# A change to a kernel

A Trainium2 kernel in Tile for eight cores. Each change is traced through the code before it is run; then its result is given, and at the end why.

## The inputs

From the reference program:

~~~python
kernel_name = 'mk_adaln_d1_jaxref_r4_2e6611'
~~~

The reference program's inputs, by name, type and shape, before any split over the cores:

~~~text
L0_attn_x: bfloat16 [16, 512, 256]
L0_attn_qkv_w: bfloat16 [768, 256]
L0_attn_qkv_b: bfloat16 [768]
L0_attn_proj_w: bfloat16 [256, 256]
L0_attn_proj_b: bfloat16 [256]
L0_ffn_gate_kernel: bfloat16 [256, 16]
L0_ffn_gate_bias: bfloat16 [16]
L0_ffn_w_gate: bfloat16 [16, 256, 128]
L0_ffn_w_up: bfloat16 [16, 256, 128]
L0_ffn_w_down: bfloat16 [16, 128, 256]
L0_ffn_sw_gate: bfloat16 [256, 256]
L0_ffn_sw_up: bfloat16 [256, 256]
L0_ffn_sw_down: bfloat16 [256, 256]
L0_c: bfloat16 [16, 256]
L0_wmod: bfloat16 [256, 1536]
~~~

## The kernel

This version passes the check below.

~~~python
from collections import deque
import ml_dtypes
import numpy as np
import concourse.tile as tile
from concourse import bass, mybir
FP = mybir.dt.float32
BF = mybir.dt.bfloat16
AF = mybir.ActivationFunctionType
ALU = mybir.AluOpType
AX = mybir.AxisListType
C = 256
NB = 2
N = 512
H = 16
E = 16
Q = 256
EPS = 1e-5
CHUNKS = [(0, 0, 2), (0, 2, 2), (1, 0, 2), (1, 2, 2)]
REACH = 70.0
SLACK = 60.0
RATE = 2.3
WAIT = 2.5
BG = 3
def input_shard_spec():
    ax = ("core_a", "core_b", "hbm")
    return {"L0_attn_x": (ax, None, None), "L0_c": (ax, None)}
def _consts():
    p = np.arange(128)
    d = p % 16
    inv = 1.0 / (10000.0 ** ((d // 2) * 2 / 16.0))
    ang = np.arange(N)[None, :] * inv[:, None]
    cos = np.cos(ang)
    sin = np.sin(ang) * np.where(d % 2 == 0, -1.0, 1.0)[:, None]
    mask = np.stack([p % 32 < 16, p % 32 >= 16, p % 32 == 16, p % 32 == 0], 1).astype(np.float32)
    tri = np.zeros((4, 4), np.float32)
    for g in range(4):
        for j in range(4):
            tri[g, j] = 1.0 if j < g else 0.0
    tri = np.broadcast_to(tri.reshape(1, 16), (128, 16))
    tof = (p[:, None] % 16 // 8 == np.arange(2)[None, :]).astype(np.float32)
    off = (p % 8 + N).astype(np.float32)[:, None]
    z = np.zeros((128, 248))
    z[p, 120 + p // 16] = 1.0
    place = np.zeros((2, 128, 128))
    for kk in range(128):
        c, h = divmod(kk, 16)
        for o in range(2):
            place[o, kk, 16 * (h % 8) + c + 8 * o] = 1.0
    blk = p[:, None] // 16 == np.arange(8)[None, :]
    f32 = np.concatenate([mask, tri, tof, off], 1).astype(np.float32)
    bf = np.concatenate([cos, sin, np.eye(128), z, place[0], place[1], blk], 1).astype(ml_dtypes.bfloat16)
    return np.ascontiguousarray(f32), np.ascontiguousarray(bf)
class K:
    def __init__(self, tc, ins, outs):
        self.tc, self.nc, self.ins, self.outs = tc, tc.nc, ins, outs
    def load(self):
        nc, w, ins = self.nc, self.wp, self.ins
        f32c, bfc = _consts()
        cf = nc.inline_tensor(f32c, name="cf32")
        cb = nc.inline_tensor(bfc, name="cbf16")
        self.x = w.tile([128, NB, 4, C], BF, name="x")
        self.qw = self.sp.tile([128, 6, C], BF, name="qw")
        self.wm = self.sp.tile([128, 2, 1536], BF, name="wm")
        self.cb = w.tile([128, 2 * N + 640], BF, name="cbt")
        self.cf = w.tile([128, 23], FP, name="cft")
        self.c = self.sp.tile([2, C], BF, name="c")
        self.brow = self.sp.tile([10, 128], BF, name="brow")
        self.pw = self.sp.tile([128, 2, C], BF, name="pw")
        x = ins["L0_attn_x"]
        wm = ins["L0_wmod"].rearrange("(k p) n -> p k n", p=128)
        qw = ins["L0_attn_qkv_w"].rearrange("(t p) c -> p t c", p=128)
        warm = w.tile([128, 1], FP, name="warm")
        nc.vector.memset(warm[:], 0.0)
        nc.scalar.activation(warm[:], warm[:], AF.Exp)
        nc.sync.dma_start(out=self.x[:, 0], in_=x[0].rearrange("(t p) c -> p t c", p=128))
        nc.scalar.dma_start(out=self.c[:], in_=ins["L0_c"][:, :])
        nc.scalar.dma_start(out=self.cb[:, 2 * N:2 * N + 128], in_=cb[:, 2 * N:2 * N + 128])
        nc.sync.dma_start(out=self.wm[:, :, 0:512], in_=wm[:, :, 0:512])
        nc.scalar.dma_start(out=self.brow[0:6, :], in_=ins["L0_attn_qkv_b"].rearrange("(t p) -> t p", p=128))
        nc.sync.dma_start(out=self.qw[:], in_=qw)
        nc.scalar.dma_start(out=self.brow[6:8, :], in_=ins["L0_attn_proj_b"].rearrange("(t p) -> t p", p=128))
        nc.gpsimd.dma_start(out=self.cf[:], in_=cf[:, :])
        nc.gpsimd.dma_start(out=self.cb[:, 2 * N + 128:], in_=cb[:, 2 * N + 128:])
        nc.sync.dma_start(out=self.cb[:, 0:2 * N], in_=cb[:, 0:2 * N])
        nc.sync.dma_start(out=self.x[:, 1], in_=x[1].rearrange("(t p) c -> p t c", p=128))
        nc.sync.dma_start(out=self.wm[:, :, 512:1536], in_=wm[:, :, 512:1536])
        nc.sync.dma_start(out=self.pw[:], in_=ins["L0_attn_proj_w"].rearrange("(t p) c -> p t c", p=128))
        self.gk = w.tile([128, 2, E], BF, name="gk")
        nc.sync.dma_start(out=self.gk[:], in_=ins["L0_ffn_gate_kernel"].rearrange("(k p) e -> p k e", p=128))
        self.gbias = w.tile([128, E], BF, name="gbias")
        nc.sync.dma_start(out=self.gbias[:], in_=ins["L0_ffn_gate_bias"].rearrange("(o e) -> o e", o=1).to_broadcast([128, E]))
        self.wg = w.tile([128, 2, 18, 128], BF, name="wg")
        self.wu = w.tile([128, 2, 18, 128], BF, name="wu")
        self.wd = w.tile([128, 18, C], BF, name="wd")
        nc.sync.dma_start(out=self.wg[:, :, 16:18], in_=ins["L0_ffn_sw_gate"].rearrange("(k p) (s m) -> p k s m", p=128, s=2))
        nc.sync.dma_start(out=self.wu[:, :, 16:18], in_=ins["L0_ffn_sw_up"].rearrange("(k p) (s m) -> p k s m", p=128, s=2))
        nc.sync.dma_start(out=self.wd[:, 16:18], in_=ins["L0_ffn_sw_down"].rearrange("(s p) h -> p s h", p=128))
        for k in range(2):
            nc.sync.dma_start(out=self.wg[:, k, 0:16], in_=ins["L0_ffn_w_gate"][:, k * 128:(k + 1) * 128, :].rearrange("e p m -> p e m"))
            nc.sync.dma_start(out=self.wu[:, k, 0:16], in_=ins["L0_ffn_w_up"][:, k * 128:(k + 1) * 128, :].rearrange("e p m -> p e m"))
        nc.sync.dma_start(out=self.wd[:, 0:16], in_=ins["L0_ffn_w_down"].rearrange("e p h -> p e h"))
        self.cos = self.cb[:, 0:N]
        self.sin = self.cb[:, N:2 * N]
        self.ident = self.cb[:, 2 * N:2 * N + 128]
        self.par = self.cf[:, 0:2]
        self.one = self.cf[:, 2:4]
        self.tri = self.cf[:, 4:20]
        self.t_of = self.cf[:, 20:22]
        self.off = self.cf[:, 22:23]
        self.band = self.cb[:, 2 * N + 128:2 * N + 376]
        self.place = self.cb[:, 2 * N + 376:2 * N + 632].rearrange("p (o m) -> p o m", o=2)
        self.blk = self.cb[:, 2 * N + 632:2 * N + 640]
        self.half = w.tile([128, 4], FP, name="half")
        nc.vector.memset(self.half[:], -0.5)
    def psum(self, shape, dt, tag, name):
        tag = "gu" if tag == "m" else tag
        return self.pp.tile(shape, dt, name=name, tag=tag, bufs={"s": 4, "o": 1, "gu": 2, "y": 1}[tag])
    def modulation(self):
        nc, w = self.nc, self.wp
        th = self.sp.tile([2, C], FP, name="cth")
        cs = self.sp.tile([2, C], FP, name="cs")
        nc.scalar.activation(th[:], self.c[:], AF.Tanh, scale=0.5)
        nc.vector.scalar_tensor_tensor(th[:], th[:], 1.0, self.c[:], ALU.add, ALU.mult)
        nc.vector.tensor_scalar(cs[:], th[:], 0.5, None, ALU.mult)
        sp = self.sp.tile([2, 3, C], BF, name="csp")
        r = self.sp.tile([2, C], FP, name="csr")
        nc.vector.tensor_copy(sp[:, 0], cs[:])
        nc.vector.tensor_tensor(r[:], cs[:], sp[:, 0], ALU.subtract)
        nc.vector.tensor_copy(sp[:, 1], r[:])
        nc.vector.tensor_tensor(sp[:, 2], r[:], sp[:, 1], ALU.subtract)
        ps = self.psum([128, 2, 3, 2], BF, "m", "cT")
        for k in range(2):
            for s in range(3):
                nc.tensor.transpose(ps[:, k, s, :], sp[:, s, k * 128:(k + 1) * 128], self.ident[0:2, 0:2])
        cT = self.sp.tile([128, 2, 6], BF, name="cTs")
        nc.vector.tensor_copy(cT[:], ps[:].rearrange("p k s b -> p k (s b)"))
        self.mod = w.tile([128, 12, 2], FP, name="mod")
        for part, (lo, hi) in enumerate(((0, 4), (4, 12))):
            mp = self.psum([128, hi - lo, 6], FP, "m", "modp")
            for j in range(lo, hi):
                for k in range(2):
                    nc.tensor.matmul(mp[:, j - lo], lhsT=self.wm[:, k, j * 128:(j + 1) * 128], rhs=cT[:, k], start=(k == 0), stop=(k == 1))
            nc.vector.tensor_reduce(self.mod[:, lo:hi], mp[:].rearrange("p j (s b) -> p j b s", b=2), AX.X, ALU.add)
            if part == 0:
                nc.vector.tensor_scalar(self.mod[:, 2:4], self.mod[:, 2:4], 1.0, None, ALU.add)
        nc.vector.tensor_scalar(self.mod[:, 8:10], self.mod[:, 8:10], 1.0, None, ALU.add)
        self.gm = {}
        for nm, j in (("a", 4), ("b", 10)):
            sg = w.tile([128, 2, 2], FP, name="sg" + nm)
            ab = w.tile([128, 2, 2], FP, name="ab" + nm)
            g = w.tile([128, 2, 2], BF, name="g" + nm)
            m = self.mod[:, j:j + 2]
            nc.vector.tensor_scalar(sg[:], m, 0.0, 2.0, ALU.is_ge, ALU.mult)
            nc.vector.tensor_scalar(ab[:], m, -1.0, None, ALU.mult)
            nc.vector.tensor_tensor(ab[:], ab[:], m, ALU.max)
            nc.vector.tensor_scalar(ab[:], ab[:], 0.25, None, ALU.max)
            nc.vector.scalar_tensor_tensor(g[:], sg[:], -1.0, ab[:], ALU.add, ALU.mult)
            self.gm[nm] = g
    def bcast_gates(self):
        nc, w = self.nc, self.wp
        self.gbc = {}
        for nm in ("a", "b"):
            t = w.tile([128, NB, C], FP, name="gbc" + nm)
            for b in range(NB):
                ps = self.psum([128, C], FP, "m", "gbp")
                for k in range(2):
                    nc.tensor.matmul(ps[:, k * 128:(k + 1) * 128], lhsT=self.gm[nm][:, k, b:b + 1].to_broadcast([128, 128]), rhs=self.ident, start=(k == 0), stop=True, skip_group_check=True)
                nc.vector.tensor_copy(t[:, b], ps[:])
                yield
            self.gbc[nm] = t
        pwT = self.sp.tile([128, 2, C], BF, name="pwT")
        ps = self.psum([128, 2, C], BF, "m", "pwp")
        for t in range(2):
            for k in range(2):
                nc.tensor.transpose(ps[:, k, t * 128:(t + 1) * 128], self.pw[:, t, k * 128:(k + 1) * 128], self.ident)
        nc.vector.tensor_copy(pwT[:], ps[:])
        yield
        self.pwg = w.tile([128, NB, 2, C], BF, name="pwg")
        for b in range(NB):
            for k in range(2):
                nc.gpsimd.tensor_tensor(self.pwg[:, b, k], pwT[:, k], self.gbc["a"][:, b], ALU.mult)
        yield
        ps = self.psum([128, C], FP, "m", "pbp")
        for k in range(2):
            nc.tensor.matmul(ps[:], lhsT=self.bcol[:, 4 + k:5 + k].to_broadcast([128, 128]), rhs=pwT[:, k], start=(k == 0), stop=False, skip_group_check=True)
        for k in range(2):
            nc.tensor.matmul(ps[:, k * 128:(k + 1) * 128], lhsT=self.bcol[:, 6 + k:7 + k].to_broadcast([128, 128]), rhs=self.ident, start=False, stop=(k == 1), skip_group_check=True)
        self.xb = w.tile([128, NB, 4, C], FP, name="xb")
        bb = self.sp.tile([128, NB, C], FP, name="bb")
        for b in range(NB):
            nc.vector.tensor_tensor(bb[:, b], ps[:], self.gbc["a"][:, b], ALU.mult)
        yield
        for b in range(NB):
            for t in range(4):
                nc.gpsimd.tensor_tensor(self.xb[:, b, t], self.x[:, b, t], bb[:, b], ALU.add)
                yield
    def weights(self):
        nc, w = self.nc, self.wp
        bs = self.sp.tile([12, 128], BF, name="bsw")
        nc.vector.tensor_copy(bs[0:8], self.brow[0:8])
        ps = self.psum([128, 8], BF, "m", "bp")
        nc.tensor.transpose(ps[:], bs[0:8], self.ident[0:8, 0:8])
        self.bcol = w.tile([128, 8], BF, name="bcol")
        nc.vector.tensor_copy(self.bcol[:], ps[:])
        sw = self.sp.tile([4, 128], BF, name="bsw2")
        sv = sw[:].rearrange("a (i two) -> a i two", two=2)
        bv = self.brow[0:4].rearrange("a (i two) -> a i two", two=2)
        nc.vector.tensor_copy(sv[:, :, 0], bv[:, :, 1])
        nc.vector.tensor_copy(sv[:, :, 1], bv[:, :, 0])
        ps2 = self.psum([128, 4], BF, "m", "bp2")
        nc.tensor.transpose(ps2[:], sw[:], self.ident[0:4, 0:4])
        self.bq = w.tile([128, 2, 4], FP, name="bq")
        nc.vector.tensor_copy(self.bq[:, 0], ps[:, 0:4])
        nc.vector.tensor_copy(self.bq[:, 1], ps2[:])
        self.wT = self.sp.tile([128, 2, 768], BF, name="wT")
        self.wR = self.sp.tile([128, 2, 512], BF, name="wR")
        for k in range(2):
            p = self.psum([128, 768], BF, "s", "wtp")
            for t in range(6):
                nc.tensor.transpose(p[:, t * 128:(t + 1) * 128], self.qw[:, t, k * 128:(k + 1) * 128], self.ident)
            nc.vector.tensor_copy(self.wT[:, k], p[:])
            src = self.wT[:, k, 0:512].rearrange("p (i two) -> p i two", two=2)
            dst = self.wR[:, k].rearrange("p (i two) -> p i two", two=2)
            nc.scalar.copy(dst[:, :, 0], src[:, :, 1])
            nc.scalar.copy(dst[:, :, 1], src[:, :, 0])
        nc.gpsimd.tensor_scalar(self.wd[:, 16:18], self.wd[:, 16:18], 0.5, None, ALU.mult)
        self.gb5 = w.tile([128, E], FP, name="gb5")
        nc.vector.tensor_scalar(self.gb5[:], self.gbias[:], 0.5, None, ALU.add)
    def ln_tiles(self, src, n, tag):
        nc, r = self.nc, self.rp
        st = r.tile([128, n, 6], FP, name="st" + tag)
        mv = r.tile([128, n, 2], FP, name="mv" + tag)
        ve = r.tile([128, n], FP, name="ve" + tag)
        rs = r.tile([128, n], FP, name="rs" + tag)
        for i in range(n):
            nc.vector.bn_stats(st[:, i], src(i))
        for i in range(n):
            nc.vector.bn_aggr(mv[:, i], st[:, i])
        nc.vector.tensor_scalar(ve[:], mv[:, :, 1], EPS, None, ALU.add)
        nc.gpsimd.tensor_tensor(rs[:], ve[:], self.half[:, 0:n], ALU.pow)
        return mv, rs
    def ln_steps(self, src, n, tag):
        nc, r = self.nc, self.rp
        st = r.tile([128, n, 6], FP, name="st" + tag)
        mv = r.tile([128, n, 2], FP, name="mv" + tag)
        ve = r.tile([128, n], FP, name="ve" + tag)
        rs = r.tile([128, n], FP, name="rs" + tag)
        for i in range(n):
            nc.vector.bn_stats(st[:, i], src(i))
            yield
        for i in range(n):
            nc.vector.bn_aggr(mv[:, i], st[:, i])
            yield
        nc.vector.tensor_scalar(ve[:], mv[:, :, 1], EPS, None, ALU.add)
        nc.gpsimd.tensor_tensor(rs[:], ve[:], self.half[:, 0:n], ALU.pow)
        return mv, rs
    def norm1(self, b):
        nc, r = self.nc, self.rp
        mv, rs = self.ln_tiles(lambda i: self.x[:, b, i], 4, "1")
        xh = r.tile([128, 4, C], BF, name="xh")
        for i in range(4):
            nc.vector.tensor_scalar(xh[:, i], self.x[:, b, i], mv[:, i, 0:1], rs[:, i:i + 1], ALU.subtract, ALU.mult)
        return xh
    def qkv(self, b, xh, ramp):
        nc, r = self.nc, self.rp
        big = "s" if ramp else "gu"
        hT = r.tile([128, 2, N], BF, name="hT")
        for k in range(2):
            ps = self.psum([128, N], BF, big, "htp")
            for i in range(4):
                nc.tensor.transpose(ps[:, i * 128:(i + 1) * 128], xh[:, i, k * 128:(k + 1) * 128], self.ident)
            if ramp:
                nc.scalar.activation(hT[:, k], ps[:], AF.Identity, scale=self.mod[:, 2 + k, b:b + 1], bias=self.mod[:, k, b:b + 1])
            else:
                nc.vector.tensor_scalar(hT[:, k], ps[:], self.mod[:, 2 + k, b:b + 1], self.mod[:, k, b:b + 1], ALU.mult, ALU.add)
        yield
        kp, qp, kk = self.kp[b], self.qp[b], self.kk
        va = self.va[b]
        nc.gpsimd.memset(va[:, :, :, 16:17], 1.0)
        qc, sqq = {}, {}
        def rope(t, dst, comp, sq, is_k):
            pa = self.psum([128, N], FP, big, "qa")
            pb = self.psum([128, N], FP, big, "qb")
            for k in range(2):
                nc.tensor.matmul(pa[:], lhsT=self.wT[:, k, t * 128:(t + 1) * 128], rhs=hT[:, k], start=(k == 0), stop=(k == 1))
            for k in range(2):
                nc.tensor.matmul(pb[:], lhsT=self.wR[:, k, t * 128:(t + 1) * 128], rhs=hT[:, k], start=(k == 0), stop=(k == 1))
            t1 = r.tile([128, N], FP, name="t1")
            t2 = r.tile([128, N], FP, name="t2")
            nc.vector.scalar_tensor_tensor(t1[:], pa[:], self.bq[:, 0, t:t + 1], self.cos, ALU.add, ALU.mult)
            nc.vector.scalar_tensor_tensor(t2[:], pb[:], self.bq[:, 1, t:t + 1], self.sin, ALU.add, ALU.mult)
            yield
            nc.gpsimd.tensor_tensor(comp, t1[:], t2[:], ALU.add)
            if ramp:
                nc.scalar.activation(sq, comp, AF.Square)
            else:
                yield
                nc.gpsimd.tensor_tensor(sq, comp, comp, ALU.mult)
            for par in range(2):
                if not is_k:
                    nc.vector.tensor_scalar(dst[:, par, t % 2], comp, self.par[:, par:par + 1], None, ALU.mult)
                elif ramp:
                    nc.scalar.activation(dst[:, par, t % 2], comp, AF.Identity, scale=self.par[:, par:par + 1], bias=self.one[:, par:par + 1])
                else:
                    nc.vector.tensor_scalar(dst[:, par, t % 2], comp, self.par[:, par:par + 1], self.one[:, par:par + 1], ALU.mult, ALU.add)
            yield
        def values():
            for i2 in range(2):
                p = self.psum([128, 2, C], FP, big, "vp")
                for i in range(2):
                    for k in range(2):
                        nc.tensor.matmul(p[:, i], lhsT=hT[:, k, (i2 * 2 + i) * 128:(i2 * 2 + i + 1) * 128], rhs=self.wT[:, k, 512:768], start=(k == 0 and i == 0), stop=(k == 1), skip_group_check=True)
                src = p[:].rearrange("p i (h d) -> p i h d", d=16)
                if ramp:
                    nc.scalar.copy(va[:, i2 * 2:i2 * 2 + 2, :, 0:16], src)
                else:
                    nc.vector.tensor_copy(va[:, i2 * 2:i2 * 2 + 2, :, 0:16], src)
                yield
        self.values = values
        def chain(ts):
            for t in ts:
                yield from rope(2 + t, kp, kk[:, 1 + 2 * t], kk[:, 4 * t], True)
            if ramp:
                for t in ts:
                    qc[t] = r.tile([128, N], BF, name="qc")
                    sqq[t] = r.tile([128, N], BF, name="sqq")
                    yield from rope(t, qp, qc[t][:], sqq[t][:], False)
            if not ramp:
                for _ in range(5):
                    yield
            nk = self.psum([128, 64], FP, "m", "nk")
            for t in ts:
                sq8 = kk[:, 4 * t].rearrange("p (n c) -> p c n", c=8)
                for c in range(8):
                    z = 120 - 16 * c - 8 * t
                    nc.tensor.matmul(nk[:], lhsT=self.band[:, z:z + 128], rhs=sq8[:, c], start=(t == ts[0] and c == 0), stop=(t == ts[-1] and c == 7))
            top = r.tile([128, 8], FP, name="top")
            ix = r.tile([128, 8], mybir.dt.uint16, name="ix")
            nc.vector.max(top[:], nk[:])
            nc.vector.max_index(ix[:], top[:], nk[:])
            tb = r.tile([128, 1], BF, name="tb")
            nc.vector.tensor_copy(tb[:], top[:, 4:5])
            ixt = r.tile([128, 2, 4], BF, name="ixt")
            nc.vector.tensor_tensor(ixt[:], ix[:, 0:4].unsqueeze(1).to_broadcast([128, 2, 4]), self.t_of.unsqueeze(2).to_broadcast([128, 2, 4]), ALU.mult)
            yield
            yield
            ip = self.psum([128, 2, 2], FP, "m", "ip")
            ixv = ixt[:].rearrange("p t (c o) -> p t c o", o=2)
            for o in range(2):
                nc.tensor.matmul(ip[:], lhsT=self.place[:, o], rhs=ixv[:, :, :, o], start=(o == 0), stop=(o == 1))
            iu = r.tile([128, 2, 4], mybir.dt.uint16, name="iu")
            nc.vector.tensor_scalar(iu[:].rearrange("p t (a c) -> p t a c", a=2), ip[:].unsqueeze(2).to_broadcast([128, 2, 2, 2]), 8.0, self.off, ALU.mult, ALU.add)
            kr = self.psum([128, 128], FP, "m", "kr")
            nc.tensor.matmul(kr[:], lhsT=tb[:].to_broadcast([128, 128]), rhs=self.ident, start=True, stop=True)
            kn = r.tile([128, H], FP, name="kn")
            nc.vector.tensor_reduce(kn[:], kr[:].rearrange("p (c h) -> p h c", c=8), AX.X, ALU.max)
            kt = {}
            for t in ts:
                kt[t] = r.tile([128, 36], BF, name=f"kt{t}")
                nc.gpsimd.indirect_copy(kt[t][:], kk[:, 2 * t:2 * t + 3].rearrange("p a n -> p (a n)"), iu[:, t, 0:3], i_know_this_is_slow=True)
            yield
            if not ramp:
                for t in ts:
                    qc[t] = r.tile([128, N], BF, name="qc")
                    sqq[t] = r.tile([128, N], BF, name="sqq")
                    yield from rope(t, qp, qc[t][:], sqq[t][:], False)
            yield "gathered"
            kb = {}
            for t in ts:
                kb[t] = r.tile([128, 8, 32], BF, name="kb")
                nc.vector.tensor_tensor(kb[t][:], kt[t][:, 0:32].unsqueeze(1).to_broadcast([128, 8, 32]), self.blk.unsqueeze(2).to_broadcast([128, 8, 32]), ALU.mult)
            yield
            yield
            nt_ = len(ts)
            mc = r.tile([128, 4, 8 * nt_], BF, name="mc", padded_shape=[128, 4, H])
            for u, t in enumerate(ts):
                for i2 in range(2):
                    p = self.psum([128, 2, 256], FP, big, "tp")
                    for i in range(2):
                        q0 = (2 * i2 + i) * 128
                        nc.tensor.matmul(p[:, i], lhsT=qc[t][:, q0:q0 + 128], rhs=kb[t][:].rearrange("p h i -> p (h i)"), start=(i == 0), stop=True, skip_group_check=True)
                    nc.vector.tensor_reduce(mc[:, 2 * i2:2 * i2 + 2, 8 * u:8 * u + 8], p[:].rearrange("p q (h i) -> p q h i", i=32), AX.X, ALU.max, negate=True)
                    yield
            nq = self.psum([128, 4, 8 * nt_], FP, "m", "nq")
            for i in range(4):
                for u, t in enumerate(ts):
                    nc.tensor.matmul(nq[:, i, 8 * u:8 * u + 8], lhsT=sqq[t][:, i * 128:(i + 1) * 128], rhs=self.blk, start=(i == 0 and u == 0), stop=True, skip_group_check=True)
            shp = [128, 4, 8 * nt_]
            d1 = r.tile(shp, FP, name="d1", padded_shape=[128, 4, H])
            d2 = r.tile(shp, FP, name="d2", padded_shape=[128, 4, H])
            fl = r.tile([128, 1], FP, name="fl")
            flb = r.tile([128, 1], BF, name="flb")
            nc.vector.tensor_scalar(d1[:], mc[:], -1.0, (REACH + SLACK) * 4.0, ALU.mult, ALU.add)
            nc.vector.scalar_tensor_tensor(d1[:], d1[:], 0.0, d1[:], ALU.max, ALU.mult)
            nc.vector.tensor_tensor(d2[:], nq[:], kn[:, 8 * ts[0]:8 * ts[-1] + 8].unsqueeze(1).to_broadcast(shp), ALU.mult)
            nc.vector.tensor_tensor(d2[:], d2[:], d1[:], ALU.is_gt)
            nc.vector.tensor_reduce(fl[:], d2[:], AX.XY, ALU.max)
            nc.vector.tensor_copy(flb[:], fl[:])
            yield
            yield
            fp = self.psum([1, 1], FP, "m", "fp")
            nc.tensor.matmul(fp[:], lhsT=flb[:], rhs=self.onec[:], start=True, stop=True)
            fi = r.tile([1, 1], mybir.dt.int32, name="fi")
            nc.vector.tensor_copy(fi[:], fp[:])
            yield
            yield "flag"
            yield
            yield
            ET = mybir.EngineType
            unsafe = nc.values_load(fi[0:1, 0:1], engines=(ET.PE, ET.DVE), min_val=0, max_val=128)
            with self.tc.If(unsafe > 0, preferred_fallthrough_block=False):
                for i in range(4):
                    for u, t in enumerate(ts):
                        for h in range(8):
                            j, par = h // 2, h % 2
                            p = self.psum([128, N], FP, big, "mx")
                            nc.tensor.matmul(p[:], lhsT=qp[32 * j:32 * j + 32, par, t, i * 128:(i + 1) * 128], rhs=kp[32 * j:32 * j + 32, par, t], start=True, stop=True)
                            nc.vector.tensor_reduce(mc[:, i, 8 * u + h:8 * u + h + 1], p[:], AX.X, ALU.max, negate=True)
                nc.vector.tensor_scalar(mc[:], mc[:], SLACK * 4.0, None, ALU.add)
            mp = self.psum([8 * nt_, 4, 128], BF, "m", "mp")
            for i in range(4):
                nc.tensor.transpose(mp[:, i], mc[:, i], self.ident)
            mT = r.tile([8 * nt_, N], BF, name="mT", bufs=1, padded_shape=[16, N])
            nc.vector.tensor_scalar(mT[:], mp[:].rearrange("a i n -> a (i n)"), SLACK * -4.0, None, ALU.add)
            for u, t in enumerate(ts):
                for par in range(2):
                    nc.sync.dma_start(out=qp[(16 if par == 0 else 0)::32, par, t], in_=mT[8 * u + par:8 * u + 8:2])
            yield
        self.chain = chain
    def attn_ticks(self, ci):
        nc, r = self.nc, self.mp
        b, t0, nt = CHUNKS[ci]
        qn, q0 = nt * 128, t0 * 128
        kp, qp = self.kp[b], self.qp[b]
        kn = 4 // nt
        for t in range(2):
            for par in range(2):
                hs = [8 * t + 2 * j + par for j in range(4)]
                pts = [r.tile([128, 4, qn], BF, name="P", bufs=8, padded_shape=[128, 4, Q]) for _ in hs]
                for k0 in range(0, 4, kn):
                    ss = [self.psum([128, kn, qn], FP, "s", "S") for _ in hs]
                    for i in range(kn):
                        kt = k0 + i
                        for j in range(4):
                            nc.tensor.matmul(ss[j][:, i], lhsT=kp[32 * j:32 * j + 32, par, t, kt * 128:(kt + 1) * 128], rhs=qp[32 * j:32 * j + 32, par, t, q0:q0 + qn], start=(i == 0), stop=True, skip_group_check=True)
                    def ex(j, k0=k0, ss=ss):
                        nc.scalar.activation(pts[j][:, k0:k0 + kn], ss[j][:], AF.Exp, scale=0.25)
                    if k0 + kn == 4:
                        for j, h in enumerate(hs):
                            self.pvq.append((ci, h, pts[j], par == 1 and j == 3))
                    yield ex
    def pv(self):
        nc, r = self.nc, self.mp
        ci, h, pt, last = self.pvq.popleft()
        b, t0, nt = CHUNKS[ci]
        qn, k = nt * 128, h // 8
        va = self.va[b]
        if h % 8 == 0:
            self.O = self.om[:, 0:nt * 136].rearrange("p (i h d) -> p i h d", i=nt, h=8)
        O = self.O
        for i in range(nt):
            for kt in range(4):
                nc.tensor.matmul(O[:, i, h % 8], lhsT=pt[:, kt, i * 128:(i + 1) * 128], rhs=va[:, kt, h], start=(kt == 0), stop=(kt == 3), skip_group_check=True)
        if last:
            if k == 0:
                self.aT[ci] = self.cp.tile([128, 2, qn], BF, name="aT", padded_shape=[128, 2, Q])
            iv = r.tile([128, nt, 8], FP, name="iv")
            nc.vector.reciprocal(iv[:], O[:, :, :, 16])
            at = r.tile([128, nt, 8, 16], BF, name="at", padded_shape=[128, 2, 8, 16])
            nc.vector.tensor_tensor(at[:], O[:, :, :, 0:16], iv[:].unsqueeze(3).to_broadcast([128, nt, 8, 16]), ALU.mult)
            self.norm_at = self.slot
            self.aux.append(self.turn(ci, k, at))
    def turn(self, ci, k, at):
        nc = self.nc
        nt = CHUNKS[ci][2]
        for _ in range(3):
            yield
        tp = self.om[:, 272:272 + nt * 64].bitcast(BF)
        for i in range(nt):
            nc.tensor.transpose(tp[:, i * 128:(i + 1) * 128], at[:, i].rearrange("p h d -> p (h d)"), self.ident)
        nc.vector.tensor_copy(self.aT[ci][:, k], tp)
        if k == 1:
            self.aux.append(self.head(ci))
        yield
    def head(self, ci):
        nc, r = self.nc, self.mp
        b, t0, nt = CHUNKS[ci]
        qn = nt * 128
        while self.done < ci - 1:
            yield
        aT = self.aT[ci]
        x2 = self.cp.tile([128, nt, C], FP, name="x2")
        yield
        yield
        pp = self.psum([128, nt, C], FP, "m", "prj")
        for i in range(nt):
            for k in range(2):
                nc.tensor.matmul(pp[:, i], lhsT=aT[:, k, i * 128:(i + 1) * 128], rhs=self.pwg[:, b, k], start=(i == 0 and k == 0), stop=(k == 1), skip_group_check=True)
        nc.vector.tensor_tensor(x2[:], pp[:], self.xb[:, b, t0:t0 + nt], ALU.add)
        yield
        mv, rs = yield from self.ln_steps(lambda i: x2[:, i], nt, "2")
        yield
        yield
        yield
        xh = r.tile([128, nt, C], BF, name="xh2")
        for i in range(nt):
            nc.vector.tensor_scalar(xh[:, i], x2[:, i], mv[:, i, 0:1], rs[:, i:i + 1], ALU.subtract, ALU.mult)
            yield
        yield
        yield
        yield
        hT = self.cp.tile([128, 2, qn], BF, name="h2T")
        tp = self.psum([128, 2, qn], BF, "m", "h2p")
        for k in range(2):
            for i in range(nt):
                nc.tensor.transpose(tp[:, k, i * 128:(i + 1) * 128], xh[:, i, k * 128:(k + 1) * 128], self.ident)
        for k in range(2):
            nc.scalar.activation(hT[:, k], tp[:, k], AF.Identity, scale=self.mod[:, 8 + k, b:b + 1], bias=self.mod[:, 6 + k, b:b + 1])
        yield
        yield
        yield
        lg = self.om[:, 400:400 + nt * E].rearrange("p (i e) -> p i e", i=nt)
        for i in range(nt):
            for k in range(2):
                nc.tensor.matmul(lg[:, i], lhsT=hT[:, k, i * 128:(i + 1) * 128], rhs=self.gk[:, k], start=(i == 0 and k == 0), stop=(k == 1), skip_group_check=True)
        th = r.tile([128, nt, E], FP, name="th")
        nc.scalar.activation(th[:], lg, AF.Tanh, scale=0.5)
        self.hd[ci] = [x2, hT, None]
        ne = 2 // nt
        self.units.extend((ci, e) for e in [16] + ([17] if ne == 1 else []) + list(range(0, 16, ne)))
        yield
        sc = r.tile([128, nt, E], FP, name="sc")
        nc.vector.scalar_tensor_tensor(sc[:], th[:], 0.5, self.gb5[:].unsqueeze(1).to_broadcast([128, nt, E]), ALU.mult, ALU.add)
        yield
        s4 = sc[:].rearrange("p t (a c) -> p (t a) c", c=2)
        psum_ = r.tile([128, 8 * nt], FP, name="psm")
        pmax = r.tile([128, 8 * nt], FP, name="pmx")
        gs = r.tile([128, 4 * nt], FP, name="gs")
        g2 = r.tile([128, 4 * nt], FP, name="g2")
        nc.vector.tensor_tensor(psum_[:], s4[:, :, 0], s4[:, :, 1], ALU.add)
        yield
        nc.vector.tensor_tensor(pmax[:], s4[:, :, 0], s4[:, :, 1], ALU.max)
        yield
        pv = psum_[:].rearrange("p (g c) -> p g c", c=2)
        mvv = pmax[:].rearrange("p (g c) -> p g c", c=2)
        nc.vector.tensor_tensor(gs[:], pv[:, :, 0], pv[:, :, 1], ALU.max)
        yield
        nc.vector.tensor_tensor(g2[:], mvv[:, :, 0], mvv[:, :, 1], ALU.add)
        yield
        nc.vector.tensor_tensor(gs[:], gs[:], g2[:], ALU.max)
        yield
        yield
        gt = r.tile([128, nt, 4, 4], FP, name="gt")
        eq = r.tile([128, nt, 4, 4], FP, name="eq")
        rk = r.tile([128, nt, 4], FP, name="rk")
        g3 = gs[:].rearrange("p (t g) -> p t g", t=nt)
        gj = g3.unsqueeze(2).to_broadcast([128, nt, 4, 4])
        gg = g3.unsqueeze(3).to_broadcast([128, nt, 4, 4])
        nc.vector.tensor_tensor(gt[:], gj, gg, ALU.is_gt)
        yield
        nc.vector.tensor_tensor(eq[:], gj, gg, ALU.is_equal)
        yield
        nc.vector.tensor_tensor(eq[:].rearrange("p t g j -> p t (g j)"), eq[:].rearrange("p t g j -> p t (g j)"), self.tri.unsqueeze(1).to_broadcast([128, nt, 16]), ALU.mult)
        yield
        nc.vector.tensor_tensor(gt[:], gt[:], eq[:], ALU.add)
        yield
        nc.vector.tensor_reduce(rk[:], gt[:], AX.X, ALU.add)
        yield
        yield
        ms = r.tile([128, nt, E], FP, name="ms")
        nc.vector.scalar_tensor_tensor(ms[:].rearrange("p t (g c) -> p (t g) c", c=4), rk[:].rearrange("p t g -> p (t g)").unsqueeze(2).to_broadcast([128, 4 * nt, 4]), 1.5, sc[:].rearrange("p t (g c) -> p (t g) c", c=4), ALU.is_lt, ALU.mult)
        yield
        yield
        m8 = r.tile([128, nt, 8], FP, name="m8")
        mr = self.mr[:, 0:nt]
        rm = r.tile([128, nt, E], FP, name="rm")
        for i in range(nt):
            nc.vector.max(m8[:, i], ms[:, i])
            yield
        nc.vector.tensor_copy(mr[:, :, 0:4], m8[:, :, 0:4])
        yield
        for i in range(nt):
            nc.vector.match_replace(rm[:, i], mr[:, i], ms[:, i], 0.0)
            yield
        yield
        wt = r.tile([128, nt, E], FP, name="wt")
        ws = r.tile([128, nt], FP, name="ws")
        nc.vector.tensor_tensor(wt[:], ms[:], rm[:], ALU.subtract)
        yield
        nc.vector.tensor_reduce(ws[:], m8[:, :, 0:4], AX.X, ALU.add)
        yield
        nc.vector.tensor_scalar(ws[:], ws[:], 1e-20, 0.8, ALU.add, ALU.mult)
        yield
        nc.vector.reciprocal(ws[:], ws[:])
        yield
        wb = r.tile([128, nt, E], BF, name="wb")
        for i in range(nt):
            nc.vector.tensor_scalar(wb[:, i], wt[:, i], ws[:, i:i + 1], None, ALU.mult)
            yield
        yield
        yield
        yield
        yield
        wbc = self.cp.tile([128, E, qn], BF, name="wbc", padded_shape=[128, E, qn])
        wp = self.om[0:16, 272:272 + nt * 64].bitcast(BF).rearrange("a (i n) -> a i n", i=nt)
        for i in range(nt):
            nc.tensor.transpose(wp[:, i], wb[:, i], self.ident)
        wT = r.tile([16, qn], BF, name="wTb")
        nc.vector.tensor_copy(wT[:], wp.rearrange("a i n -> a (i n)"))
        yield
        wd = self.dp.tile([16, qn], BF, name="wdr")
        nc.sync.dma_start(out=wd[:], in_=wT[:])
        nc.sync.dma_start(out=wbc[:], in_=wd[:].unsqueeze(0).to_broadcast([128, E, qn]))
        self.hd[ci][2] = wbc
        self.ready[ci] = self.now + WAIT
        yield
    def unit(self):
        nc, r = self.nc, self.mp
        if self.units and len(self.pend) < 11:
            ci, e = self.units.popleft()
            b, t0, nt = CHUNKS[ci]
            qn, ne = nt * 128, 2 // nt
            hT = self.hd[ci][1]
            gu = self.psum([128, 2, ne, qn], FP, "gu", "gu")
            for j, wsrc in enumerate((self.wg, self.wu)):
                for v in range(ne):
                    for k in range(2):
                        nc.tensor.matmul(gu[:, j, v], lhsT=wsrc[:, k, e + v], rhs=hT[:, k], start=(j == 0 and v == 0 and k == 0), stop=(k == 1), skip_group_check=True)
            t = r.tile([128, ne, qn], BF, name="tg", bufs=3)
            nc.scalar.activation(t[:], gu[:, 0], AF.Tanh, scale=0.5)
            a = r.tile([128, ne, qn], BF, name="ag", bufs=3)
            nc.vector.scalar_tensor_tensor(a[:], t[:], 1.0, gu[:, 0], ALU.add, ALU.mult)
            self.step()
            self.step()
            c1 = r.tile([128, ne, qn], BF, name="c1", bufs=12)
            nc.vector.tensor_tensor(c1[:], a[:], gu[:, 1], ALU.mult)
            self.step()
            self.step()
            self.pend.append((ci, e, c1))
        if self.pend and (self.pend[0][1] >= 16 or self.ready.get(self.pend[0][0], 1e9) <= self.now):
            ci, e, c1 = self.pend.popleft()
            nt = CHUNKS[ci][2]
            ne = 2 // nt
            if e < 16:
                c2 = r.tile([128, ne, nt * 128], BF, name="c2", bufs=5)
                nc.gpsimd.tensor_tensor(c2[:], c1[:], self.hd[ci][2][:, e:e + ne], ALU.mult)
            else:
                c2 = c1
            self.dq.append((ci, e, c2))
        if self.dq and (len(self.dq) > 3 or not self.pend):
            self.down()
    def down(self):
        nc, r = self.nc, self.mp
        ci, e, cc = self.dq.popleft()
        b, t0, nt = CHUNKS[ci]
        ne = 2 // nt
        if e == 16:
            self.y = self.psum([128, nt, C], FP, "y", "y")
        y = self.y
        for v in range(ne):
            for i in range(nt):
                nc.tensor.matmul(y[:, i], lhsT=cc[:, v, i * 128:(i + 1) * 128], rhs=self.wd[:, e + v], start=(e == 16 and v == 0 and i == 0), stop=(e + v == 15), skip_group_check=True)
        if e + ne == 16:
            yg = r.tile([128, nt, C], FP, name="yg", bufs=1)
            nc.vector.tensor_tensor(yg[:], y[:], self.gbc["b"][:, b].unsqueeze(1).to_broadcast([128, nt, C]), ALU.mult)
            mine = self.cp.tile([128, nt, C], BF, name="mine", bufs=3, padded_shape=[128, 2, C])
            nc.vector.tensor_tensor(mine[:], yg[:], self.hd[ci][0][:], ALU.add)
            self.done += 1
            self.aux.append(self.emit(ci, mine))
    def emit(self, ci, mine):
        nc = self.nc
        b, t0, nt = CHUNKS[ci]
        for _ in range(4):
            yield
        cc, every = self.cc, self.every[ci]
        inc = cc.remote_dma_broadcast_einops(every[:], mine[:].rearrange("p i c -> p (i c)"), remote_sem=cc.sems[ci], repeat="R p f -> S R p f")
        cc.wait_inc(cc.sems[ci], inc, acquire=[every[:]])
        for _ in range(40):
            yield
        ov = self.outs[0].rearrange("(r b) (t p) c -> p r b t c", b=2, p=128)
        for i in range(nt):
            nc.sync.dma_start(out=ov[:, :, b, t0 + i].rearrange("p r c -> r p c"), in_=every[:, :, i * C:(i + 1) * C])
        yield
    def step(self):
        while self.aux:
            if next(self.aux[0], "end") == "end":
                self.aux.popleft()
                continue
            if len(self.aux) > 1:
                self.aux.rotate(-1)
            return
    def second(self):
        yield from self.first_chain
        yield from self.bcast_gates()
        yield from self.qkv(1, self.xh1, False)
        yield from self.chain([0, 1])
        yield from self.values()
    def main(self):
        bg = self.second()
        acc = 0.0
        for ci, (b, _, nt) in enumerate(CHUNKS):
            if b == 1:
                drain(bg)
            per = 2 if nt == 2 else 4
            for n_tick, ex in enumerate(self.attn_ticks(ci)):
                if ci == 0 and n_tick >= (4 if nt == 2 else 2):
                    drain(self.first_chain)
                self.now += 1
                ex(0)
                ex(1)
                acc += RATE
                n = int(acc)
                acc -= n
                n += len(self.units) > 16
                lead = 0 if self.units else 4
                if n and self.units:
                    self.unit()
                self.steps(lead)
                self.pvs(per // 2)
                next(bg, None)
                next(bg, None)
                ex(2)
                self.steps(2 + lead)
                ex(3)
                if n > 1 and self.units:
                    for _ in range(n - 1):
                        self.unit()
                self.pvs(per // 2)
                self.steps(2 + lead)
                for _ in range(BG):
                    next(bg, None)
        while self.pvq or self.aux or self.units or self.pend or self.dq:
            self.now += 0.4
            self.pvs(2)
            self.step()
            self.step()
            self.step()
            self.unit()
    def steps(self, n):
        for _ in range(n):
            self.step()
    def pvs(self, n):
        self.slot += 1
        n += len(self.pvq) > 5
        for _ in range(n):
            if self.pvq:
                if self.pvq[0][1] % 8 == 0 and self.slot - self.norm_at < 2:
                    return
                self.pv()
    def run(self):
        tc = self.tc
        ET = mybir.EngineType
        with (
            tc.tile_pool(name="wp", bufs=1) as self.wp,
            tc.tile_pool(name="sp", bufs=1) as self.sp,
            tc.tile_pool(name="pp", bufs=1, space=bass.MemoryType.PSUM) as self.pp,
            tc.tile_pool(name="dp", bufs=2, space=bass.MemoryType.DRAM) as self.dp,
            tc.tile_pool(name="rp", bufs=2) as self.rp,
            tc.tile_pool(name="cp", bufs=2) as self.cp,
            tc.tile_pool(name="mp", bufs=2) as self.mp,
        ):
            nc = self.nc
            self.aT, self.hd, self.ready, self.now = {}, {}, {}, 0.0
            self.load()
            self.onec = self.wp.tile([128, 1], BF, name="onec")
            nc.vector.memset(self.onec[:], 1.0)
            self.mr = self.wp.tile([128, 2, 8], FP, name="mr")
            nc.gpsimd.memset(self.mr[:], -3.0e38)
            self.kk = self.sp.tile([128, 5, N], BF, name="kk")
            nc.gpsimd.memset(self.kk[:, 2], 0.0)
            self.qp = [self.wp.tile([128, 2, 2, N], BF, name=f"qp{b}") for b in range(NB)]
            self.kp = [self.wp.tile([128, 2, 2, N], BF, name=f"kp{b}") for b in range(NB)]
            self.va = [self.wp.tile([128, 4, H, 17], BF, name=f"va{b}") for b in range(NB)]
            self.om = self.pp.tile([128, 512], FP, name="om", tag="o", bufs=1)
            xh = [self.norm1(0)]
            self.modulation()
            self.weights()
            self.pvq, self.aux, self.units, self.pend, self.dq = deque(), deque(), deque(), deque(), deque()
            self.slot, self.norm_at, self.done = 0, -9, 0
            drain(self.qkv(0, xh[0], True))
            ch0, self.first_chain = self.chain([0]), self.chain([1])
            to(ch0, "flag")
            to(self.first_chain, "gathered")
            self.xh1 = self.norm1(1)
            drain(self.values())
            drain(ch0)
            self.every = [self.dp.tile([8, 128, nt * C], BF, name=f"every{i}", bufs=1) for i, (_, _, nt) in enumerate(CHUNKS)]
            with tc.collective(replica_groups=[list(range(8))], shared_outs=[e[:] for e in self.every], sems=len(CHUNKS)) as self.cc:
                with tc.manual_schedule(engines={ET.PE, ET.Activation, ET.DVE, ET.Pool, ET.SP}):
                    self.main()
def to(g, mark):
    for x in g:
        if x == mark:
            return
def drain(g):
    for _ in g:
        pass
def kernel(tc, ins, outs):
    K(tc, ins, outs).run()
~~~

## The check

Each version is built for the chip and then run in the instruction-level simulator with its race detector on. The run must end, and the outputs must be finite and agree with the reference within bounds. A version can fail by a data race, a semaphore race, a deadlock, NaN or inf, wrong values, a read of memory that it has not written, or a refusal by the build. The simulator fills memory that was never written with NaN and refuses most reads of bytes that still belong to an earlier tile. Tile gives a tile its slot at its first write; tiles of one tag take their slots in the order in which the code first writes them, while other ready work may be reordered; a deadlock over slots is found when the kernel is built.

## Change 1, to the kernel above

~~~diff
--- before.py
+++ after.py
@@ -15,11 +15,11 @@
 E = 16
 Q = 256
 EPS = 1e-5
-CHUNKS = [(0, 0, 2), (0, 2, 2), (1, 0, 2), (1, 2, 2)]
+CHUNKS = [(0, 0, 1), (0, 1, 2), (0, 3, 1), (1, 0, 2), (1, 2, 1), (1, 3, 1)]
 REACH = 70.0
 SLACK = 60.0
 RATE = 2.3
-WAIT = 2.5
+WAIT = 3.0
 BG = 3
 def input_shard_spec():
     ax = ("core_a", "core_b", "hbm")
@@ -434,6 +434,8 @@
         kp, qp = self.kp[b], self.qp[b]
         kn = 4 // nt
         for t in range(2):
+            if b == 0 and t == 1:
+                drain(self.first_chain)
             for par in range(2):
                 hs = [8 * t + 2 * j + par for j in range(4)]
                 pts = [r.tile([128, 4, qn], BF, name="P", bufs=8, padded_shape=[128, 4, Q]) for _ in hs]
@@ -463,7 +465,7 @@
                 nc.tensor.matmul(O[:, i, h % 8], lhsT=pt[:, kt, i * 128:(i + 1) * 128], rhs=va[:, kt, h], start=(kt == 0), stop=(kt == 3), skip_group_check=True)
         if last:
             if k == 0:
-                self.aT[ci] = self.cp.tile([128, 2, qn], BF, name="aT", padded_shape=[128, 2, Q])
+                self.aT[ci] = self.cp.tile([128, 2, qn], BF, name="aT", bufs=4, padded_shape=[128, 2, Q])
             iv = r.tile([128, nt, 8], FP, name="iv")
             nc.vector.reciprocal(iv[:], O[:, :, :, 16])
             at = r.tile([128, nt, 8, 16], BF, name="at", padded_shape=[128, 2, 8, 16])
@@ -473,8 +475,7 @@
     def turn(self, ci, k, at):
         nc = self.nc
         nt = CHUNKS[ci][2]
-        for _ in range(3):
-            yield
+        yield from self.lag(1.0)
         tp = self.om[:, 272:272 + nt * 64].bitcast(BF)
         for i in range(nt):
             nc.tensor.transpose(tp[:, i * 128:(i + 1) * 128], at[:, i].rearrange("p h d -> p (h d)"), self.ident)
@@ -490,8 +491,7 @@
             yield
         aT = self.aT[ci]
         x2 = self.cp.tile([128, nt, C], FP, name="x2")
-        yield
-        yield
+        yield from self.lag(0.75)
         pp = self.psum([128, nt, C], FP, "m", "prj")
         for i in range(nt):
             for k in range(2):
@@ -507,8 +507,7 @@
             nc.vector.tensor_scalar(xh[:, i], x2[:, i], mv[:, i, 0:1], rs[:, i:i + 1], ALU.subtract, ALU.mult)
             yield
         yield
-        yield
-        yield
+        yield from self.lag(0.75)
         hT = self.cp.tile([128, 2, qn], BF, name="h2T")
         tp = self.psum([128, 2, qn], BF, "m", "h2p")
         for k in range(2):
@@ -517,8 +516,7 @@
         for k in range(2):
             nc.scalar.activation(hT[:, k], tp[:, k], AF.Identity, scale=self.mod[:, 8 + k, b:b + 1], bias=self.mod[:, 6 + k, b:b + 1])
         yield
-        yield
-        yield
+        yield from self.lag(0.75)
         lg = self.om[:, 400:400 + nt * E].rearrange("p (i e) -> p i e", i=nt)
         for i in range(nt):
             for k in range(2):
@@ -598,9 +596,7 @@
             nc.vector.tensor_scalar(wb[:, i], wt[:, i], ws[:, i:i + 1], None, ALU.mult)
             yield
         yield
-        yield
-        yield
-        yield
+        yield from self.lag(0.75)
         wbc = self.cp.tile([128, E, qn], BF, name="wbc", padded_shape=[128, E, qn])
         wp = self.om[0:16, 272:272 + nt * 64].bitcast(BF).rearrange("a (i n) -> a i n", i=nt)
         for i in range(nt):
@@ -670,16 +666,15 @@
     def emit(self, ci, mine):
         nc = self.nc
         b, t0, nt = CHUNKS[ci]
-        for _ in range(4):
-            yield
-        cc, every = self.cc, self.every[ci]
-        inc = cc.remote_dma_broadcast_einops(every[:], mine[:].rearrange("p i c -> p (i c)"), remote_sem=cc.sems[ci], repeat="R p f -> S R p f")
+        yield from self.lag(0.75)
+        cc, every, last = self.cc, self.every[ci], ci == len(CHUNKS) - 1
+        inc = cc.remote_dma_broadcast_einops(every[:], mine[:].rearrange("p i c -> p (i c)"), remote_sem=cc.sems[ci], repeat="R p f -> S p R f" if last else "R p f -> S R p f")
         cc.wait_inc(cc.sems[ci], inc, acquire=[every[:]])
-        for _ in range(40):
-            yield
+        yield from self.lag(4.0)
         ov = self.outs[0].rearrange("(r b) (t p) c -> p r b t c", b=2, p=128)
         for i in range(nt):
-            nc.sync.dma_start(out=ov[:, :, b, t0 + i].rearrange("p r c -> r p c"), in_=every[:, :, i * C:(i + 1) * C])
+            dst = ov[:, :, b, t0 + i]
+            nc.sync.dma_start(out=dst if last else dst.rearrange("p r c -> r p c"), in_=every[:, :, i * C:(i + 1) * C])
         yield
     def step(self):
         while self.aux:
@@ -702,16 +697,14 @@
             if b == 1:
                 drain(bg)
             per = 2 if nt == 2 else 4
-            for n_tick, ex in enumerate(self.attn_ticks(ci)):
-                if ci == 0 and n_tick >= (4 if nt == 2 else 2):
-                    drain(self.first_chain)
-                self.now += 1
+            for ex in self.attn_ticks(ci):
                 ex(0)
                 ex(1)
                 acc += RATE
                 n = int(acc)
                 acc -= n
                 n += len(self.units) > 16
+                self.now += 0.25
                 lead = 0 if self.units else 4
                 if n and self.units:
                     self.unit()
@@ -719,13 +712,18 @@
                 self.pvs(per // 2)
                 next(bg, None)
                 next(bg, None)
+                self.now += 0.25
                 ex(2)
                 self.steps(2 + lead)
                 ex(3)
                 if n > 1 and self.units:
                     for _ in range(n - 1):
+                        self.now += 0.25
                         self.unit()
+                else:
+                    self.now += 0.25
                 self.pvs(per // 2)
+                self.now += 0.25
                 self.steps(2 + lead)
                 for _ in range(BG):
                     next(bg, None)
@@ -739,6 +737,10 @@
     def steps(self, n):
         for _ in range(n):
             self.step()
+    def lag(self, d):
+        t = self.now + d
+        while self.now < t:
+            yield
     def pvs(self, n):
         self.slot += 1
         n += len(self.pvq) > 5
@@ -784,7 +786,8 @@
             self.xh1 = self.norm1(1)
             drain(self.values())
             drain(ch0)
-            self.every = [self.dp.tile([8, 128, nt * C], BF, name=f"every{i}", bufs=1) for i, (_, _, nt) in enumerate(CHUNKS)]
+            self.every = [self.dp.tile([8, 128, nt * C], BF, name=f"every{i}", bufs=1) for i, (_, _, nt) in enumerate(CHUNKS[:-1])]
+            self.every.append(self.cp.tile([128, 8, CHUNKS[-1][2] * C], BF, name="every_s", bufs=1))
             with tc.collective(replica_groups=[list(range(8))], shared_outs=[e[:] for e in self.every], sems=len(CHUNKS)) as self.cc:
                 with tc.manual_schedule(engines={ET.PE, ET.Activation, ET.DVE, ET.Pool, ET.SP}):
                     self.main()
~~~

### Trace

1. Hunks in order.
 - `CHUNKS`: six chunks with nt = 1,2,1,2,1,1; `WAIT` 2.5 to 3.0.
 - `attn_ticks`: drains `first_chain` before t == 1 of batch 0.
 - `aT`: `bufs=4`.
 - `turn`, `head`, `emit`: counted yields become `lag(d)`, measured on `self.now`.
 - `emit`: the last chunk uses the layout "S p R f" and a direct store.
 - `main`: the old drain goes, and `now` advances in quarters.
 - New `lag` method.
 - `every`: the last buffer is the SBUF tile `every_s` in `cp`.

2. Chunk coverage. Batch 0 has tiles 0 | 1,2 | 3 and batch 1 has 0,1 | 2 | 3, so all eight are covered. With nt = 1, `kn = 4`, so S is [128,4,128] fp32 = 2 KiB, one bank. Four S tiles, om, two gu and one y make 8 banks. In om, O uses 0:136, the transposes 272:336 and the logits 400:416, all disjoint. Each PV group runs kt 0..3 without another start in between. The Trainium skill's PSUM page says a first matmul clears bits over the bank but not data, so finished heads survive. Closed.

3. Does t = 1 read `qp` before it is ready? The new drain stands ahead of the t == 1 matmuls. `bg` is suspended when main resumes `attn_ticks`, so the generator is not re-entered; `bg` then finds `first_chain` exhausted and continues. At that moment all four `ex` of the previous tick are emitted, so "s" slots can be freed. Closed.

4. P slots, 8. For nt = 1, `per//2 = 2`, two calls per tick. Chunk 0: ticks 1 and 2 consume 4 heads each; tick 3 returns once on `slot - norm_at < 2` and leaves 2; tick 4 leaves 1. In chunk 2 the backlog alternates 4 and 3. Chunk 3 starts with 3 + 4 = 7 and peaks at 4 + 4 = 8. No `ex` needs a ninth slot. A popped tile is always written: with 6 queued, three pops reach only j = 0. Closed.

5. `aT`, 4 slots: `aT[4]` needs the projection of head(0) and `aT[5]` that of head(1). Head(1) passes `while self.done < ci - 1` at done = 0. x2, h2T and wbc have two slots, and the same gate leaves two chunks alive. Closed.

6. Last emit. `every_s` is [128,8,256] bf16, 4 KiB per partition. The destination `ov[:, :, b, t0 + i]` is (p, r, c), matching `every[:, :, 0:256]`. The store follows `wait_inc(..., acquire=[every[:]])`. Whether the collective accepts an SBUF shared output lies in builder code not printed, so nothing is concluded.

7. Now the c1 tiles, which feed `pend` and `dq`. `c1` has `bufs=12`. An entry with e < 16 frees its slot when Pool computes c2; an entry with e >= 16 keeps it until `down`, because of `c2 = c1`. `unit` appends while `len(self.pend) < 11`, pops at most one, and calls `down` only on `len(self.dq) > 3 or not self.pend`. In its attention ticks main starts its `unit` calls only while `self.units` is not empty.

8. Chunk 0 has nt = 1, so ne = 2 and its units are 16,0,2,...,14: nine. Unit 16 goes straight down because `pend` is empty. The other eight wait for `ready[0]`. From the logits, head(0) needs about 25 yields, a lag of 0.75 and WAIT 3.0, roughly 5.5 ticks. Nine units at 2.3 per tick are used in about 4. Main then stops calling `unit`, with `pend` holding eight chunk-0 entries.

9. Chunk 1 has nt = 2 and 18 units: 16,17,0..15. By the P count of step 4, the last heads of chunks 0 and 1 come at ticks 5 and 13. With turn lag 1.0 and three head lags of 0.75 plus yields, the logits come near ticks 9 and 17. `ready[0]` falls near 15. So chunk 1's units start with eight old entries in `pend`, all ready.

10. Calls of `unit` counted from there.
 - Calls 1 to 8 append 16,17,0..5 and pop chunk 0's eight; `dq` ends as three chunk-0 entries, 10, 12 and 14.
 - Call 9 appends 6, pops 16, downs 10. Call 10 appends 7, pops 17, downs 12. `dq` = [14 of chunk 0, 16, 17]; `pend` = 0..7.
 - Unless `ready[1]` has come, calls 11 and 12 append 8 and 9. `pend` = 10 entries; live c1 = 10 + 2 = 12, all slots.
 - Call 13 sees 10 < 11 and writes c1 for unit 10, a thirteenth live tile.

11. Can `ready[1]` come before call 13? At 2.3 calls per tick plus one extra for `len(self.units) > 16`, twelve calls take about 5 ticks. A tick adds 0.75 + 0.25(n-1) to `now`, about 1.1, so about 5.5 units. After its logits head(1) needs about 28 yields, then lag 0.75, one yield, then WAIT 3.0. The fixed part is 3.75, leaving about 1.75 units for some 29 yields. A tick with units has `lead` = 0: 4 steps plus 4 per appended unit, about 13. Alone, the yields need about 2.3 units.

12. They are not alone. Chunk 2 takes only four ticks, so its second turn starts near tick 18, and head(2) follows, spinning in `while self.done < ci - 1` because done is 0. `rotate(-1)` gives it every second step. The yields then last until about tick 21, and `ready[1]` comes near tick 25, against call 13 at 22 or 23. In the old schedule chunk 2 took eight ticks and WAIT was 2.5, so head(1) had the steps nearly to itself, and its wait just fits the same count of 13.

13. Does the thirteenth write merely stall? Its slot must come from 16 or 17 of chunk 1, freed by `down` on PE. The `down` of 16 writes the new y, and tag "y" has one slot, so it waits for `yg` of chunk 0, a DVE read. That `yg` is emitted by the `down` of entry 14, which runs only when `dq` exceeds three, after unit 0 of chunk 1 is popped, hence after call 13. Under `tc.manual_schedule` with DVE listed, `yg` stands behind the blocked c1 write in DVE's order. The Trainium skill's PSUM page calls the VectorE queue strict FIFO. The cycle is c1 -> down(16) -> y slot -> yg -> c1.

14. Other boundaries. Entry into an nt = 1 chunk holds only one e = 16 tile, so 11 + 1 = 12 fits. Entry into chunk 3 has the same shape as chunk 1 but later. The shortage of `unit` calls when `units` is empty is resolved by the tail loop, which calls `unit` unconditionally.

15. Weighing. Bank layout, P, aT and drain order hold. The remote layout is unproven. The fault found is the c1 ring of 12 against 11 pending plus two held shared-expert tiles, met when `ready[1]` arrives after call 13. The tick estimates put it late by one to three ticks. The forecast is a slot cycle found when the kernel is built; the remaining doubt is the tick arithmetic.

Verdict before the run: it deadlocks (chance of passing: 33 in 100).

### Result

The version passed the check.

## Why change 1 passed

A near version deadlocked:

~~~text
concourse.bass_interp.DeadlockException: Deadlock detected!
Tile aT_3109 (needed by I-3233, InstTensorCopy from kernel.py::480) is waiting for a slot of tag 'aT' (without tag= or offset=, a tile's tag is its name) of pool 'cp' (bufs=2); all of that tag's slots are held by aT_2461, aT_2815.
If the tiles on a line above must be live at the same time, raise bufs= for their tag or give some of them another tag.
Core 0, ins I-3235, InstTensorTensor from kernel.py::630 deadlocked waiting for instruction I-3233, InstTensorCopy from kernel.py::480 to start in instruction I-3235
[cut]
~~~

From that version to this one:

~~~diff
--- before.py
+++ after.py
@@ -435,4 +435,6 @@
         kn = 4 // nt
         for t in range(2):
+            if b == 0 and t == 1:
+                drain(self.first_chain)
             for par in range(2):
                 hs = [8 * t + 2 * j + par for j in range(4)]
@@ -464,5 +466,5 @@
         if last:
             if k == 0:
-                self.aT[ci] = self.cp.tile([128, 2, qn], BF, name="aT", padded_shape=[128, 2, Q])
+                self.aT[ci] = self.cp.tile([128, 2, qn], BF, name="aT", bufs=4, padded_shape=[128, 2, Q])
             iv = r.tile([128, nt, 8], FP, name="iv")
             nc.vector.reciprocal(iv[:], O[:, :, :, 16])
@@ -696,7 +698,5 @@
                 drain(bg)
             per = 2 if nt == 2 else 4
-            for n_tick, ex in enumerate(self.attn_ticks(ci)):
-                if ci == 0 and n_tick >= (4 if nt == 2 else 2):
-                    drain(self.first_chain)
+            for ex in self.attn_ticks(ci):
                 ex(0)
                 ex(1)
~~~

The easiest place to break was the `aT` ring. `turn` writes `self.aT[ci]` with `nc.vector.tensor_copy(self.aT[ci][:, k], tp)`, and the slot is freed only after `head`'s projection matmuls read it. `head` first spins in `while self.done < ci - 1`, so short chunks can finish attention and need a new `aT` while older projections are not yet issued.

With two slots that happened: aT_3109, needed by I-3233 (InstTensorCopy), waited while aT_2461 and aT_2815 held both slots. I-3235, an InstTensorTensor, waited for I-3233 to start; likely it is `unit`'s c1 multiply, behind it in VectorE's order under `tc.manual_schedule`. The freeing projection was therefore likely emitted later, behind work that could not proceed. The message does not name the chunks.

`bufs=4` prevents this. With six chunks, only `aT[4]` and `aT[5]` reuse slots, those of `aT[0]` and `aT[1]`. The gates of those heads, `done < -1` and `done < 0`, never hold, so their projections do not wait for `done`.

The deciding rule comes from the message and the code: under a fixed engine order, a reader that frees a slot must not depend on work queued behind the write that reuses it. Whether `bufs=4` alone suffices is not run.

On a chip. No chip run of this version is shown, and a pass in the simulator leaves that open.

The trace in hindsight. Step 5 closed the real risk, but steps 10 to 13 then forecast a deadlock on `c1`. The occupancy count is right if `ready[1]` stays late: eleven pending plus units 16 and 17 make thirteen against `bufs=12`. The false step is 13, where it says that the slot must come from unit 16 or 17. Step 7 had already said that an entry with e < 16 frees its slot when Pool computes c2. The c2 of chunk 1's unit 0 is emitted after call 13 but runs on Pool. It needs only its earlier c1, `wbc`, whose DMA was emitted before, and one of the five c2 slots, so it does not wait for the blocked DVE write. It frees a slot, the thirteenth write merely stalls, and the cycle does not close.

The timing in steps 11 and 12 is approximate but need not have failed. A hand count of `acc`, `now` and `aux.rotate(-1)` from the printed code puts call 13 at `now` near 23.0 and `ready[1]` near 24.5, so `ready[1]` is indeed late.

Step 15 rested its forecast on the cycle of step 13 and placed its remaining doubt only in the tick arithmetic.

To carry over. When a change makes work chunks shorter while a gate such as `done < ci - 1` delays the reader, recount for every ring which earlier reader frees the reused slot. Before forecasting a deadlock, list every reader that can free a slot and the engine it runs on: one on another engine can free it even when it is emitted after the blocked write.
